# A change to a kernel

A Trainium2 kernel in Tile for eight cores. Each change is traced through the code before it is run; then its result is given, and at the end why.

## The inputs

From the reference program:

~~~python
kernel_name = 'mk_adaln_ffn_d1_seqx_r4_d07a2f'
~~~

The reference program's inputs, by name, type and shape, before any split over the cores:

~~~text
x: bfloat16 [64, 64, 1024]
cond_512: bfloat16 [64, 128]
L0_cond_weights: bfloat16 [4, 64, 64, 3]
L0_cond_biases: bfloat16 [4, 64]
L0_cond_mod_w: bfloat16 [4, 64, 128]
L0_cond_mod_b: bfloat16 [4, 64]
L0_ffn_W_up: bfloat16 [1024, 1024]
L0_ffn_gate_w: bfloat16 [4, 1024]
L0_ffn_expert_bias: bfloat16 [4]
L0_ffn_lora_A: bfloat16 [4, 8, 1024]
L0_ffn_lora_B: bfloat16 [4, 1024, 8]
~~~

## The kernel

This version passes the check below. Lines that stand in the diff are not repeated here, as marked.

~~~python
import math
from concourse import mybir, bass
from concourse.masks import make_identity
from concourse.libnrt import (
    PhysicalAddress, get_dma_mask_from_physical, logical_to_physical_core_id)
F32 = mybir.dt.float32
BF = mybir.dt.bfloat16
H = mybir.dt.float16
U32 = mybir.dt.uint32
ALU = mybir.AluOpType
ACT = mybir.ActivationFunctionType
AX = mybir.AxisListType
B, C, L, NP = 8, 64, 1024, 4
SC = 1.0 / 24.0
EPS = 1e-8
CORES = ("core_a", "core_b", "hbm")
def input_shard_spec():
    return {"x": (CORES, None, None), "cond_512": (CORES, None)}
def kernel(tc, ins, outs):
    nc = tc.nc
    V, S, G, T, SP = nc.vector, nc.scalar, nc.gpsimd, nc.tensor, nc.sync
    x, cond = ins["x"], ins["cond_512"]
    w, bias = ins["L0_cond_weights"], ins["L0_cond_biases"]
    mw, mb = ins["L0_cond_mod_w"], ins["L0_cond_mod_b"]
    wup, gw = ins["L0_ffn_W_up"], ins["L0_ffn_gate_w"]
    eb, la, lb = ins["L0_ffn_expert_bias"], ins["L0_ffn_lora_A"], ins["L0_ffn_lora_B"]
    out = outs[0].rearrange("b t h -> (b t) h")
    with (
# ... lines 29 to 35 stand in the diff
    ):
        lo, hi = slice(0, 64), slice(64, 128)
        half = (lo, hi)
        def bank():
            return PC.tile([128, 512], F32, name="pc")
        DUM = K.tile([1, 8], F32, name="DUM")
        V.memset(DUM[:], 1.0)
        S.sqrt(DUM[:], DUM[:])
        WN = K.tile([128, 2, 64, 3], BF, name="WN")
        SP.dma_start(out=WN[lo], in_=w[0:2].rearrange("t o i k -> o t (i k)"))
        SP.dma_start(out=WN[hi], in_=w[2:4].rearrange("t o i k -> o t (i k)"))
        MW = K.tile([128, 2, 128], BF, name="MW")
        SP.dma_start(out=MW[:], in_=mw.rearrange("l i d -> (l i) d").rearrange("(t p) d -> p t d", t=2))
        CN = K.tile([8, 128], BF, name="CN")
        S.dma_start(out=CN[:], in_=cond[:, :])
        RB = K.tile([8, 64], BF, name="RB")
        S.dma_start(out=RB[0:4], in_=mb[:, :])
        S.dma_start(out=RB[4:8], in_=bias[:, :])
        ZW = K.tile([128, 256], BF, name="ZW")
        V.memset(ZW[:], 0.0)
        XW = K.tile([64, 2, B, 8], BF, name="XW")
        V.memset(XW[:], 0.0)
        IB = K.tile([128, 128], BF, name="IB")
        make_identity(nc, IB[:])
        WR = K.tile([128, 64, 3], BF, name="WR")
        G.dma_start(out=WR[lo], in_=w[2])
        G.dma_start(out=WR[hi], in_=w[0])
        XN = K.tile([128, NP, 1032], BF, name="XN")
        xv = x.rearrange("b c l -> (b c) l").rearrange("(p q) l -> q p l", p=NP)
        G.dma_start(out=XN[:, 0, 4:1028], in_=xv[:, 0])
        G.dma_start(out=XW[:, 0, :, 1:8], in_=x[:, :, 0:7].rearrange("b c l -> c b l"))
        G.dma_start(out=XW[:, 1, :, 0:7], in_=x[:, :, 1017:1024].rearrange("b c l -> c b l"))
        GAN = K.tile([36, 1024], BF, name="GAN")
# ... lines 69 to 74 stand in the diff
        wps = PX.tile([128, 512], F32, name="px")
        def warm(n):
            for _ in range(n):
                T.matmul(wps[:, 0:256], ZW[:, 0:128], ZW[:], start=True, stop=True)
        ONE = K.tile([1, 128], BF, name="ONE")
        V.memset(ONE[:], 1.0)
        V.memset(XN[:, :, 0:4], 0.0)
        V.memset(XN[:, :, 1028:1032], 0.0)
        IH = K.tile([128, 128], H, name="IH")
# ... lines 84 to 91 stand in the diff
        ZMS = [K.tile([128, 128], H, name=f"ZM{i}") for i in range(2)]
        for t in ZMS:
            V.memset(t[:], 0.0)
        CA = K.tile([128, 6, 64], F32, name="CA")
        V.memset(CA[:, 3:6], 0.0)
        XFA = K.tile([128, 2, 64], BF, name="XFA")
        XFB = K.tile([128, 2, 64], BF, name="XFB")
        V.memset(XFA[:], 0.0)
        V.memset(XFB[:], 0.0)
        def win(name, P_, n, dt=H):
            v = n + 1
            s = 8 * v
            t = K.tile([P_, 2 * (s + 1) + 2], dt, name=name)
            V.memset(t[:], 0.0)
            wv = t[:, 1:1 + 2 * s].rearrange("p (w b v) -> p w b v", w=2, b=8)[:, :, :, 0:n - 1]
            rv = (t[:, 0:2 * (s + 1)].rearrange("p (w r) -> p w r", w=2)[:, :, 0:s]
                  .rearrange("p w (b v) -> p w b v", b=8)[:, :, :, 0:n])
            return wv, rv
        X1w, X1r = win("X1", 64, 7)
        Zw, Zr = win("Z", 128, 6)
        Yw, Yr = win("Y", 128, 5)
        LBT = K.tile([128, 1024], BF, name="LBT")
        V.memset(LBT[:], 0.0)
        warm(11)
        SQ = K.tile([128, 2, 64, 3], BF, name="SQ")
        S.activation(out=SQ[:], in_=WN[:], func=ACT.Square)
        MT = K.tile([128, 4, 64], BF, name="MT")
        CT = K.tile([128, 8], BF, name="CT")
        p = bank()
        for u in range(3):
            for k in range(3):
                for r in range(2):
                    n = 2 * u + r
                    ks = [q for q in range(3) if 0 <= n - q <= 3]
                    if k in ks:
                        T.matmul(p[half[r], u * 128:(u + 1) * 128], WN[:, 1, :, k],
                                 (IB if n - k in (0, 3) else I3)[:], start=k == ks[0], stop=k == ks[-1],
                                 skip_group_check=True)
        pv = p[:, 0:384].rearrange("p (u l o) -> p u l o", u=3, l=2)
        W1T = K.tile([128, 3, 64], H, name="W1T")
        W3T = K.tile([128, 3, 64], H, name="W3T")
        S.copy(W3T[:], pv[:, :, 1])
        p = bank()
        for t in range(2):
            T.matmul(p[:, t * 128:(t + 1) * 128], MW[:, t, :], IB[:], start=True, stop=True)
        T.matmul(p[:, 256:264], CN[:], IB[0:8, 0:8], start=True, stop=True)
        V.tensor_copy(out=MT[:].rearrange("p l i -> p (l i)"), in_=p[:, 0:256])
        V.tensor_copy(out=CT[:], in_=p[:, 256:264])
        p = bank()
        for t in range(2):
            for k in range(3):
                T.matmul(p[lo, t * 128:(t + 1) * 128], SQ[:, t, :, k], IB[:], start=k == 0, stop=k == 2)
        QT = K.tile([64, 2, 2, 64], BF, name="QT")
        S.copy(QT[:].rearrange("p t l o -> p (t l o)"), p[lo, 0:256])
        CV = K.tile([128, 6, 64], H, name="CV")
        wk = WN[:, 1].rearrange("p i k -> p k i")
        V.tensor_copy(out=CA[:, 0:3], in_=wk)
# ... lines 149 to 155 stand in the diff
            T.matmul(pr_[r], RB[:], sel, start=True, stop=False, skip_group_check=True)
            for l in range(4):
                T.matmul(pr_[r, l], MT[:, l], CT[:], start=False, stop=l == 3, skip_group_check=True)
        SB = K.tile([128, 8, 8], F32, name="SB")
# ... lines 160 to 166 stand in the diff
        pd = bank()
        for l in (2, 0, 1, 3):
            for r in half:
                T.matmul(pd[r, l * 8:l * 8 + 8], QT[:, l % 2, l // 2], S2[:, l], start=True, stop=True)
        DM = K.tile([128, 4, 8], F32, name="DM")
# ... lines 172 to 237 stand in the diff
                        T.matmul(pf[j][half[s], 64 * o0:64 * (o0 + e1 - e0 + 1)], lhs,
# ... lines 239 to 345 stand in the diff
            T.matmul(pw, wt[:], Zr[:, :, :, o:o + 4], start=n == 0, stop=n == 2)
        for n, wt in enumerate((CF, XFA, XFB)):
# ... lines 348 to 364 stand in the diff
                T.matmul(p[r, 256:264], W3T[:, t], YS[:], start=t == 0, stop=t == 2)
# ... lines 366 to 384 stand in the diff
        OB = [K.tile([128, n], BF, name=f"OB{c}") for c, (_, _, n) in enumerate(chunks)]
        def evac(pr, po):
            XC = W.tile([128, 2, 512], H, name="XC")
            b = 2 * pr
            S.activation(out=XC[:, 0], in_=po[0][:], func=ACT.Identity, bias=ob[:, b:b + 1], scale=osc[:, b:b + 1])
            V.tensor_scalar(out=XC[:, 1], in0=po[1][:], scalar1=osc[:, b + 1:b + 2], scalar2=ob[:, b + 1:b + 2],
                            op0=ALU.mult, op1=ALU.add)
            V.tensor_copy(out=XC[hi, :, 509:512], in_=ET[hi, b:b + 2])
            V.tensor_copy(out=XC[lo, :, 0:3], in_=ET[lo, b:b + 2])
            return XC
        def transp(XC):
            px = PX.tile([128, 2, 4, 128], H, name="px")
            XT = W.tile([128, 2, 4, 2, 64], H, name="XT")
# ... lines 398 to 403 stand in the diff
            return XT
# ... lines 405 to 423 stand in the diff
            T.transpose(pz[:], ZM[:], IH[:])
            ZT = W.tile([128, 128], H, name="ZT")
            V.tensor_copy(out=ZT[:], in_=pz[:])
            return ZT
        def ffn(pf, XT, c0, n, ks):
            for k in ks:
                T.matmul(pf[:, 0:n], XT[:, k // 4, k % 4], WT[:, k, c0:c0 + n], start=k == 0, stop=False)
        def finish_chunk(c, pf, ZT):
            pr, c0, n = chunks[c]
# ... lines 433 to 491 stand in the diff
        ov = out.rearrange("(r p t) h -> p t r h", r=8, p=NP)
        with tc.collective(replica_groups=[list(range(8))], shared_outs=[t[:] for t in LD],
                           sems=len(chunks)) as cc:
            for arm in tc.SwitchCoreId([mybir.EngineType.Pool, mybir.EngineType.SP]):
                rank = arm.logical % 8
                base = arm.logical - rank
                phys = [logical_to_physical_core_id(base + q, arm.node_id_4 & 1, trn_type="TRN2") for q in range(8)]
                if rank:
                    pa = PhysicalAddress.from_phys(phys[0])
                    mask = get_dma_mask_from_physical(arm.pa.phys, phys[0])
                    for c in range(len(chunks)):
                        cc.remote_dma(LD[c][:, rank - 1, :], OB[c][:], remote_sem=cc.sems[c],
                                      pid=pa.pnc, routing_id=pa.rid, dma_engine_mask=mask)
                else:
                    cc.wait_entry_barrier(synchronizes=[t[:] for t in LD])
                    n_inc = sum(bin(get_dma_mask_from_physical(q, phys[0])).count("1") for q in phys[1:])
                    for c, (pr, c0, n) in enumerate(chunks):
                        cs = slice(c0, c0 + n)
                        G.dma_start(out=ov[pr, :, 0, cs], in_=OB[c][:])
                        cc.wait_inc(cc.sems[c], n_inc, acquire=[LD[c][:]])
                        SP.dma_start(out=ov[pr, :, 1:8, cs], in_=LD[c][:])
~~~

## The check

Each version is built for the chip and then run in the instruction-level simulator with its race detector on. The run must end, and the outputs must be finite and agree with the reference within bounds. A version can fail by a data race, a semaphore race, a deadlock, NaN or inf, wrong values, a read of memory that it has not written, or a refusal by the build. The simulator fills memory that was never written with NaN and refuses most reads of bytes that still belong to an earlier tile. Tile gives a tile its slot at its first write; tiles of one tag take their slots in the order in which the code first writes them, while other ready work may be reordered; a deadlock over slots is found when the kernel is built.

## Change 1, to the kernel above

~~~diff
--- before.py
+++ after.py
@@ -29,7 +29,7 @@
         tc.sbuf_pool(name="cst", bufs=1) as K,
         tc.sbuf_pool(name="wrk", bufs=2) as W,
         tc.psum_pool(name="psC", bufs=3) as PC,
-        tc.psum_pool(name="psO", bufs=2) as PO,
+        tc.psum_pool(name="psA", bufs=2) as PA,
         tc.psum_pool(name="psX", bufs=1) as PX,
         tc.psum_pool(name="psF", bufs=2) as PF,
         tc.manual_schedule(),
@@ -69,6 +69,11 @@
         G.dma_start(out=GAN[0:4], in_=gw[:, :])
         G.dma_start(out=GAN[4:36], in_=la.rearrange("e r h -> (e r) h"))
         G.dma_start(out=XN[:, 1, 4:1028], in_=xv[:, 1])
+        LBN = K.tile([128, 4, 8, 8], BF, name="LBN")
+        G.dma_start(out=LBN[:].rearrange("p e t r -> p e (t r)"), in_=lb.rearrange("e (p t) r -> p e (t r)", t=8))
+        EB = K.tile([1, 8], BF, name="EB")
+        V.memset(EB[:], -3.0e38)
+        G.dma_start(out=EB[:, 0:4], in_=eb[:].unsqueeze(0))
         WT = K.tile([128, 8, 1024], BF, name="WT")
         for k in range(8):
             SP.dma_start_transpose(out=WT[:, k, :], in_=wup[:, k * 128:(k + 1) * 128])
@@ -84,8 +89,8 @@
         V.tensor_copy(out=IH[:], in_=IB[:])
         I3 = K.tile([128, 128], BF, name="I3")
         V.tensor_scalar(out=I3[:], in0=IB[:], scalar1=3.0, scalar2=None, op0=ALU.mult)
-        LGS = K.tile([128, 8], F32, name="LGS")
-        V.memset(LGS[:], -3.0e38)
+        GAT = K.tile([128, 8, 40], BF, name="GAT")
+        V.memset(GAT[:, :, 4:8], 0.0)
         AXT = [K.tile([128, 5, 64], H, name=f"AX{i}") for i in range(8)]
         for t in AXT:
             V.memset(t[:, 0:5:4], 0.0)
@@ -149,7 +154,12 @@
         for j, c in ((1, 3.0), (2, 3.0), (3, 1.0)):
             V.scalar_tensor_tensor(out=CA[:, j:j + 3], in0=wk, scalar=c, in1=CA[:, j:j + 3],
                                    op0=ALU.mult, op1=ALU.add)
-        p = PO.tile([128, 512], F32, name="po")
+        V.tensor_copy(out=CV[:], in_=CA[:])
+        IOT = K.tile([128, 4, 8], F32, name="IOT")
+        G.iota(IOT[:], pattern=[[1, 4], [0, 8]], base=0, channel_multiplier=0,
+               allow_small_or_imprecise_dtypes=True)
+        LBP = K.tile([128, 8, 4, 8], BF, name="LBP")
+        p = PA.tile([128, 512], F32, name="pa")
         pr_ = p[:, 0:64].rearrange("p (j b) -> p j b", j=8)
         sel = IB[0:8, 0:8].unsqueeze(2).broadcast_to([8, 8, 8])
         for r in half:
@@ -160,7 +170,7 @@
         V.tensor_copy(out=SB[:], in_=pr_)
         S2 = K.tile([64, 4, 8], BF, name="S2")
         V.tensor_tensor(out=S2[:], in0=SB[lo, 0:4], in1=SB[lo, 0:4], op=ALU.mult)
-        pw_ = PO.tile([128, 512], F32, name="po")
+        pw_ = PA.tile([128, 512], F32, name="pa")
         for k in range(3):
             for r in half:
                 T.matmul(pw_[r, k * 128:(k + 1) * 128], WN[:, 0, :, k], IB[:], start=True, stop=True)
@@ -172,66 +182,76 @@
         V.tensor_scalar(out=DM[:], in0=pd[:, 0:32].rearrange("p (a b) -> p a b", a=4),
                         scalar1=SC * SC, scalar2=EPS, op0=ALU.mult, op1=ALU.add)
         S.sqrt(DM[:], DM[:])
+        WF = K.tile([128, 3, 2, 64], BF, name="WF")
+        S.copy(WF[:].rearrange("p k l o -> p (k l o)"), pw_[:, 0:384])
+        CF = K.tile([128, 2, 64], BF, name="CF")
+        G.tensor_copy(out=CF[lo, 0], in_=WF[lo, 1, 1])
+        G.tensor_copy(out=CF[lo, 1], in_=WF[lo, 0, 1])
+        G.tensor_copy(out=CF[hi, 0], in_=WF[hi, 2, 1])
+        G.tensor_copy(out=CF[hi, 1], in_=WF[hi, 1, 1])
+        G.tensor_copy(out=XFA[hi, 0], in_=WF[hi, 0, 1])
+        G.tensor_copy(out=XFB[lo, 1], in_=WF[lo, 2, 1])
         C2 = K.tile([128, 2, 64], BF, name="C2")
         V.tensor_copy(out=C2[lo], in_=WR[lo, :, 1:3].rearrange("p i k -> p k i"))
         V.tensor_copy(out=C2[hi], in_=WN[hi, 0, :, 0:2].rearrange("p i k -> p k i"))
         V.reciprocal(DM[:, 2], DM[:, 2])
-        warm(7)
+        pgat = bank()
+        for k in range(8):
+            T.matmul(pgat[:, k * 36:(k + 1) * 36], GAN[:, k * 128:(k + 1) * 128], IB[0:36, 0:36],
+                     start=True, stop=True)
+        warm(6)
         def sb2(name, a, b, c, P_=128):
             t = K.tile([P_, 8], F32, name=name)
             V.scalar_tensor_tensor(out=t[:], in0=a, scalar=c, in1=b, op0=ALU.mult, op1=ALU.mult)
             return t
         asc = sb2("asc", DM[:, 2], SB[:, 3], 0.125)
         FS = [K.tile([128, 9, 64], H, name=f"FS{pr}") for pr in range(NP)]
-        def comp_ax(g, eng):
-            for i in range(4):
-                b = 4 * g + i
-                if eng[i] is S:
+        def comp_ax(pr):
+            for i, b in enumerate((2 * pr, 2 * pr + 1)):
+                if i:
                     S.mul(AXT[b][:, 1:4], W3T[:], asc[:, b:b + 1])
                 else:
-                    eng[i].tensor_scalar(out=AXT[b][:, 1:4], in0=W3T[:], scalar1=asc[:, b:b + 1], scalar2=None,
-                                         op0=ALU.mult)
-        def comp_g(g, bk, i2):
-            ii = (2 * i2, 2 * i2 + 1)
-            pgs = [bk() for _ in ii]
-            for i, pg in zip(ii, pgs):
-                T.matmul(pg[:, 0:320], C2[:], AXT[4 * g + i][:], start=True, stop=False, skip_group_check=True)
-            for i, pg in zip(ii, pgs):
-                T.matmul(pg[lo, 128:320], WN[hi, 0, :, 2], AXT[4 * g + i][hi, 1:4], start=False, stop=True,
+                    V.tensor_scalar(out=AXT[b][:, 1:4], in0=W3T[:], scalar1=asc[:, b:b + 1], scalar2=None,
+                                    op0=ALU.mult)
+        def comp_g(pr, bk):
+            pgs = [bk() for _ in range(2)]
+            for i, pg in enumerate(pgs):
+                T.matmul(pg[:, 0:320], C2[:], AXT[2 * pr + i][:], start=True, stop=False, skip_group_check=True)
+            for i, pg in enumerate(pgs):
+                T.matmul(pg[lo, 128:320], WN[hi, 0, :, 2], AXT[2 * pr + i][hi, 1:4], start=False, stop=True,
                          skip_group_check=True)
-                T.matmul(pg[hi, 0:192], WR[lo, :, 0], AXT[4 * g + i][lo, 1:4], start=False, stop=True,
+                T.matmul(pg[hi, 0:192], WR[lo, :, 0], AXT[2 * pr + i][lo, 1:4], start=False, stop=True,
                          skip_group_check=True)
             return pgs
-        def comp_gs(g, i2, pgs):
+        def comp_gs(pr, pgs):
             out_ = []
             for j, pg in enumerate(pgs):
-                i = 2 * i2 + j
-                b = 4 * g + i
-                GS = W.tile([128, 5, 64], H, name=f"GS{i}")
+                GS = W.tile([128, 5, 64], H, name=f"GS{j}")
                 (S.mul if j else V.tensor_scalar_mul)(GS[:].rearrange("p t o -> p (t o)"), pg[:, 0:320],
-                                                      gsc[:, b:b + 1])
+                                                      gsc[:, 2 * pr + j:2 * pr + j + 1])
                 out_.append(GS)
             return out_
-        def comp_h(g, j, GS):
+        def comp_h(pr, GS):
             ph = bank()
             for n, d in enumerate((0, -1, 1)):
                 for s in range(2):
-                    r = half[s ^ j]
+                    r = half[s ^ (pr == 3)]
                     T.matmul(ph[r, 64 * (d + 1):64 * (d + 6)], W1T[:, 1 - d], GS[s][:], start=n == 0,
                              stop=n == 2, skip_group_check=True)
             return ph
-        def comp_hs(g, j, ph):
-            HS = W.tile([128, 7, 64], H, name=f"HS{j}")
-            (V.tensor_scalar_mul if j else S.mul)(HS[:].rearrange("p t o -> p (t o)"), ph[:, 0:448],
-                                                  hsc[:, g, j:j + 1])
+        def comp_hs(pr, ph):
+            HS = W.tile([128, 7, 64], H, name=f"HS{pr % 2}")
+            hf = HS[:].rearrange("p t o -> p (t o)")
+            S.mul(hf[:, 0:192], ph[:, 0:192], hsc[:, pr:pr + 1])
+            V.tensor_scalar_mul(hf[:, 192:448], ph[:, 192:448], hsc[:, pr:pr + 1])
             return HS
-        def comp_f(g, HS, f):
+        def comp_f(prs, HS, f):
             u0, n_u, ks = ((-4, 5, (0, 1, 2)), (1, 4, (2, 1, 0)))[f]
-            pf = [bank() for _ in range(2)]
+            pf = [bank() for _ in prs]
             for n, k in enumerate(ks):
                 e0, e1 = max(u0 - (k - 1), -3), min(u0 + n_u - 1 - (k - 1), 3)
                 o0 = e0 + (k - 1) - u0
-                for j in range(2):
+                for j in range(len(prs)):
                     for s in range(2):
                         rh = s ^ j
                         lhs = WR[hi, :, k] if rh else WN[lo, 0, :, k]
@@ -239,107 +259,106 @@
                                  HS[j][half[rh], e0 + 3:e1 + 4],
                                  start=n == 0, stop=n == 2, skip_group_check=True)
             return pf
-        def comp_fs(g, f, pf):
+        def comp_fs(prs, f, pf):
             u0, n_u = ((-4, 5), (1, 4))[f]
-            for j in range(2):
-                pr = 2 * g + j
+            for j, pr in enumerate(prs):
                 dst = FS[pr][:, u0 + 4:u0 + 4 + n_u].rearrange("p t o -> p (t o)")
                 (S.mul if j ^ f else V.tensor_scalar_mul)(dst, pf[j][:, 0:64 * n_u], fsc[:, pr:pr + 1])
-        pobank = lambda: PO.tile([128, 512], F32, name="po")
+        pabank = lambda: PA.tile([128, 512], F32, name="pa")
         pfbank = lambda: PF.tile([128, 512], F32, name="pf")
-        comp_ax(0, (V, S, V, S))
-        gsc = sb2("gsc", SB[:, 1], SB[:, 2], SC)
-        V.tensor_copy(out=CV[:], in_=CA[:])
-        V.tensor_copy(out=W1T[:], in_=pv[:, :, 0])
-        WF = K.tile([128, 3, 2, 64], BF, name="WF")
-        S.copy(WF[:].rearrange("p k l o -> p (k l o)"), pw_[:, 0:384])
-        g01 = comp_g(0, pfbank, 0)
-        g23 = comp_g(0, bank, 1)
-        V.reciprocal(DM[:, 0:2], DM[:, 0:2])
-        hs0 = sb2("hs0", DM[:, 0], DM[:, 1], SC / 4)
-        GS01 = comp_gs(0, 0, g01)
-        hsc = K.tile([128, 2, 2], F32, name="hsc")
-        hv = hs0[:].rearrange("p (g a) -> p g a", a=4)
-        V.tensor_copy(out=hsc[lo], in_=hv[lo, :, 0:4:3])
-        V.tensor_copy(out=hsc[hi], in_=hv[hi, :, 1:3])
-        GS23 = comp_gs(0, 1, g23)
-        hA = comp_h(0, 0, GS01)
-        fsc = K.tile([128, NP], F32, name="fsc")
-        for s in range(2):
-            V.tensor_scalar(out=fsc[half[s]], in0=SB[half[s], 0, s::2], scalar1=SC, scalar2=None, op0=ALU.mult)
         def bcast(ap, n):
             return ap.unsqueeze(1).unsqueeze(3).broadcast_to([ap.shape[0], 2, 8, n])
         def stage(P_, n, pw, ps, scale, bvec, wv, sout, fix=None):
             t = W.tile([P_, 2, 8, n], F32, name=f"wt{n}")
-            V.tensor_tensor(out=t[:], in0=pw, in1=bcast(scale, n), op=ALU.mult)
+            E.tensor_tensor(out=t[:], in0=pw, in1=bcast(scale, n), op=ALU.mult)
             if sout is not None:
                 u = W.tile([P_, 8], F32, name="wst")
-                V.tensor_tensor(out=u[:], in0=ps, in1=scale, op=ALU.mult)
+                E.tensor_tensor(out=u[:], in0=ps, in1=scale, op=ALU.mult)
             if fix is not None:
                 fix(t)
             if sout is not None:
-                V.tensor_tensor(out=sout, in0=u[:], in1=bvec, op=ALU.add)
-            V.tensor_tensor(out=wv, in0=t[:], in1=bcast(bvec, n), op=ALU.add)
+                E.tensor_tensor(out=sout, in0=u[:], in1=bvec, op=ALU.add)
+            E.tensor_tensor(out=wv, in0=t[:], in1=bcast(bvec, n), op=ALU.add)
         def wview(p, P_, n):
             return p[0:P_, 0:16 * n].rearrange("p (w b n) -> p w b n", w=2, b=8)
+        def evec(name, op, a, b, P_=128, dt=F32):
+            t = K.tile([P_, 8], dt, name=name)
+            if op is None:
+                E.tensor_copy(out=t[:], in_=a)
+            elif isinstance(b, float):
+                E.tensor_scalar(out=t[:], in0=a, scalar1=b, scalar2=None, op0=op)
+            else:
+                E.tensor_tensor(out=t[:], in0=a, in1=b, op=op)
+            return t
+        E = G
+        comp_ax(0)
+        comp_ax(1)
+        V.reciprocal(DM[:, 0:2], DM[:, 0:2])
+        hs0 = sb2("hs0", DM[:, 0], DM[:, 1], SC / 4)
+        gsc = sb2("gsc", SB[:, 1], SB[:, 2], SC)
+        V.tensor_copy(out=W1T[:], in_=pv[:, :, 0])
         XS = K.tile([64, 2, B, 8], H, name="XS")
-        V.tensor_tensor(out=XS[:], in0=XW[:], in1=bcast(SB[lo, 0], 8), op=ALU.mult)
-        c1 = K.tile([64, 8], F32, name="c1")
-        V.tensor_tensor(out=c1[:], in0=SB[lo, 4], in1=DM[lo, 1], op=ALU.mult)
-        d01 = K.tile([64, 8], F32, name="d01")
-        V.tensor_scalar(out=d01[:], in0=hs0[lo], scalar1=4.0, scalar2=None, op0=ALU.mult)
-        X1S = K.tile([64, 8], H, name="X1S")
-        V.tensor_copy(out=X1S[:], in_=c1[:])
-        CF = K.tile([128, 2, 64], BF, name="CF")
-        G.tensor_copy(out=CF[lo, 0], in_=WF[lo, 1, 1])
-        G.tensor_copy(out=CF[lo, 1], in_=WF[lo, 0, 1])
-        G.tensor_copy(out=CF[hi, 0], in_=WF[hi, 2, 1])
-        G.tensor_copy(out=CF[hi, 1], in_=WF[hi, 1, 1])
-        G.tensor_copy(out=XFA[hi, 0], in_=WF[hi, 0, 1])
-        G.tensor_copy(out=XFB[lo, 1], in_=WF[lo, 2, 1])
-        EB = K.tile([1, 4], BF, name="EB")
-        G.dma_start(out=EB[:], in_=eb[:].unsqueeze(0))
-        LBN = K.tile([128, 4, 8, 8], BF, name="LBN")
-        G.dma_start(out=LBN[:].rearrange("p e t r -> p e (t r)"), in_=lb.rearrange("e (p t) r -> p e (t r)", t=8))
-        G.dma_start(out=XN[:, 2:4, 4:1028], in_=xv[:, 2:4])
-        IOT = K.tile([128, 4, 8], F32, name="IOT")
-        G.iota(IOT[:], pattern=[[1, 4], [0, 8]], base=0, channel_multiplier=0,
-               allow_small_or_imprecise_dtypes=True)
-        LBP = K.tile([128, 8, 4, 8], BF, name="LBP")
-        G.tensor_copy(out=LBP[:], in_=LBN[:].rearrange("p e t r -> p t e r"))
-        pL = PO.tile([128, 512], F32, name="po")
+        E.tensor_tensor(out=XS[:], in0=XW[:], in1=bcast(SB[lo, 0], 8), op=ALU.mult)
+        g0 = comp_g(0, pfbank)
+        g1 = comp_g(1, pabank)
+        GS0 = comp_gs(0, g0)
+        hsc = K.tile([128, NP], F32, name="hsc")
+        V.tensor_copy(out=hsc[lo, 0:3], in_=hs0[lo, 0:6:2])
+        V.tensor_copy(out=hsc[hi, 0:3], in_=hs0[hi, 1:6:2])
+        c1 = evec("c1", ALU.mult, SB[lo, 4], DM[lo, 1], 64)
+        d01 = evec("d01", ALU.mult, hs0[lo], 4.0, 64)
+        pL = PX.tile([128, 512], F32, name="px")
         pw = wview(pL, 64, 6)
         for k in range(3):
             T.matmul(pw, WF[lo, k, 0], XS[:, :, :, k:k + 6], start=k == 0, stop=k == 2)
-        hB = comp_h(0, 1, GS23)
         stage(64, 6, pw, None, d01[:], c1[:], X1w, None)
-        HSA = comp_hs(0, 0, hA)
-        HSB = comp_hs(0, 1, hB)
-        g4 = K.tile([128, 8], F32, name="g4")
-        V.tensor_scalar(out=g4[:], in0=gsc[:], scalar1=0.25, scalar2=None, op0=ALU.mult)
-        zb = K.tile([128, 8], F32, name="zb")
-        zq = K.tile([128, 8], F32, name="zq")
-        V.scalar_tensor_tensor(out=zb[:], in0=SB[:, 5], scalar=2.0, in1=SB[:, 2], op0=ALU.mult, op1=ALU.mult)
-        V.tensor_scalar(out=zq[:], in0=zb[:], scalar1=0.125, scalar2=None, op0=ALU.mult)
-        m3 = K.tile([128, 8], F32, name="m3")
-        V.tensor_scalar(out=m3[:], in0=asc[:], scalar1=8.0 * SC, scalar2=None, op0=ALU.mult)
-        b23 = K.tile([128, 8], F32, name="b23")
-        V.tensor_tensor(out=b23[:], in0=SB[:, 6], in1=SB[:, 3], op=ALU.mult)
-        def zfix(t):
-            V.tensor_tensor(out=t[lo, 0, :, 0], in0=t[lo, 0, :, 0], in1=zq[lo], op=ALU.subtract)
-            V.tensor_tensor(out=t[hi, 1, :, 4], in0=t[hi, 1, :, 4], in1=zq[hi], op=ALU.subtract)
-        pL = PO.tile([128, 512], F32, name="po")
+        X1S = evec("X1S", None, c1[:], None, 64, H)
+        h0 = comp_h(0, GS0)
+        GS1 = comp_gs(1, g1)
+        HS0 = comp_hs(0, h0)
+        h1 = comp_h(1, GS1)
+        pL = PX.tile([128, 512], F32, name="px")
         pw, p2 = wview(pL, 128, 5), pL[:, 256:264]
         for d in range(3):
             T.matmul(pw, CV[lo, 4 - 2 * d:6 - 2 * d, :], X1r[:, :, :, d:d + 5], start=d == 0, stop=d == 2)
         for d in range(3):
             T.matmul(p2, CV[lo, 4 - 2 * d:6 - 2 * d, :], X1S[:], start=d == 0, stop=d == 2)
+        g4 = evec("g4", ALU.mult, gsc[:], 0.25)
+        zb0 = evec("zb0", ALU.mult, SB[:, 5], 2.0)
+        zb = evec("zb", ALU.mult, zb0[:], SB[:, 2])
+        zq = evec("zq", ALU.mult, zb[:], 0.125)
+        def zfix(t):
+            E.tensor_tensor(out=t[lo, 0, :, 0], in0=t[lo, 0, :, 0], in1=zq[lo], op=ALU.subtract)
+            E.tensor_tensor(out=t[hi, 1, :, 4], in0=t[hi, 1, :, 4], in1=zq[hi], op=ALU.subtract)
         ZS = K.tile([128, 8], H, name="ZS")
         stage(128, 5, pw, p2, g4[:], zb[:], Zw, ZS[:], zfix)
-        f0 = comp_f(0, (HSA, HSB), 0)
-        comp_fs(0, 0, f0)
-        f1 = comp_f(0, (HSA, HSB), 1)
-        comp_fs(0, 1, f1)
+        m3 = evec("m3", ALU.mult, asc[:], 8.0 * SC)
+        b23 = evec("b23", ALU.mult, SB[:, 6], SB[:, 3])
+        G.tensor_copy(out=LBP[:], in_=LBN[:].rearrange("p e t r -> p t e r"))
+        E.tensor_copy(out=hsc[lo, 3:4], in_=hs0[lo, 7:8])
+        E.tensor_copy(out=hsc[hi, 3:4], in_=hs0[hi, 6:7])
+        fsc = K.tile([128, NP], F32, name="fsc")
+        for s in range(2):
+            V.tensor_scalar(out=fsc[half[s]], in0=SB[half[s], 0, s::2], scalar1=SC, scalar2=None, op0=ALU.mult)
+        fa = comp_f((0,), (HS0,), 0)
+        fb = comp_f((0,), (HS0,), 1)
+        comp_fs((0,), 0, fa)
+        comp_fs((0,), 1, fb)
+        HS1 = comp_hs(1, h1)
+        fa = comp_f((1,), (HS1,), 0)
+        comp_fs((1,), 0, fa)
+        def apply_mm(pr, us, po):
+            for u in us:
+                for s in range(2):
+                    r = half[s]
+                    for h in range(2):
+                        T.matmul(po[s][64 * h:64 * h + 64, :], FS[pr][r, u, :],
+                                 XN[r, pr, u + 512 * h:u + 512 * h + 512], start=u == 0, stop=u == 8)
+        po = [pfbank() for _ in range(2)]
+        apply_mm(0, range(0, 2), po)
+        fb = comp_f((1,), (HS1,), 1)
+        comp_fs((1,), 1, fb)
+        apply_mm(0, range(2, 4), po)
         pL = PX.tile([128, 512], F32, name="px")
         pw, p2 = wview(pL, 128, 4), pL[:, 256:264]
         for n, (wt, o) in enumerate(((CF, 1), (XFA, 0), (XFB, 2))):
@@ -348,17 +367,15 @@
             T.matmul(p2, wt[:], ZS[:], start=n == 0, stop=n == 2)
         YS = K.tile([128, 8], H, name="YS")
         stage(128, 4, pw, p2, m3[:], b23[:], Yw, YS[:])
-        def apply_mm(pr, us, po):
-            for u in us:
-                for s in range(2):
-                    r = half[s]
-                    for h in range(2):
-                        T.matmul(po[s][64 * h:64 * h + 64, :], FS[pr][r, u, :],
-                                 XN[r, pr, u + 512 * h:u + 512 * h + 512], start=u == 0, stop=u == 8)
-        po = [pobank() for _ in range(2)]
-        apply_mm(0, range(0, 6), po)
-        comp_ax(1, (V, S, V, S))
-        p = bank()
+        V.reciprocal(DM[:, 3], DM[:, 3])
+        osc = evec("osc", ALU.mult, DM[:, 3], SC)
+        e8 = evec("e8", ALU.mult, osc[:], 0.125)
+        apply_mm(0, range(4, 8), po)
+        comp_ax(2)
+        comp_ax(3)
+        S.copy(GAT[:, :, 0:4], pgat[:, 0:288].rearrange("p (k n) -> p k n", k=8)[:, :, 0:4])
+        S.copy(GAT[:, :, 8:40], pgat[:, 0:288].rearrange("p (k n) -> p k n", k=8)[:, :, 4:36])
+        p = PX.tile([128, 512], F32, name="px")
         for h in range(2):
             r = half[h]
             for t in range(3):
@@ -366,19 +383,15 @@
             for t in range(3):
                 T.matmul(p[r, 0:24].rearrange("p (b n) -> p b n", b=8), W3T[:, t], Yr[:, h, :, t:t + 3],
                          start=t == 0, stop=t == 2)
-        V.reciprocal(DM[:, 3], DM[:, 3])
-        osc = K.tile([128, 8], F32, name="osc")
-        V.tensor_scalar(out=osc[:], in0=DM[:, 3], scalar1=SC, scalar2=None, op0=ALU.mult)
-        e8 = K.tile([128, 8], F32, name="e8")
-        V.tensor_scalar(out=e8[:], in0=osc[:], scalar1=0.125, scalar2=None, op0=ALU.mult)
         ob = K.tile([128, 8], F32, name="ob")
-        V.tensor_tensor(out=ob[:], in0=p[:, 256:264], in1=e8[:], op=ALU.mult)
+        E.tensor_tensor(out=ob[:], in0=p[:, 256:264], in1=e8[:], op=ALU.mult)
+        E.tensor_tensor(out=ob[:], in0=ob[:], in1=SB[:, 7], op=ALU.add)
         ET = K.tile([128, 8, 3], F32, name="ET")
         b3 = lambda a: a.unsqueeze(2).broadcast_to([128, 8, 3])
-        V.tensor_tensor(out=ET[:], in0=p[:, 0:24].rearrange("p (b n) -> p b n", b=8), in1=b3(e8[:]), op=ALU.mult)
-        V.tensor_tensor(out=ob[:], in0=ob[:], in1=SB[:, 7], op=ALU.add)
-        V.tensor_tensor(out=ET[:], in0=ET[:], in1=b3(SB[:, 7]), op=ALU.add)
-        apply_mm(0, range(6, 9), po)
+        E.tensor_tensor(out=ET[:], in0=p[:, 0:24].rearrange("p (b n) -> p b n", b=8), in1=b3(e8[:]), op=ALU.mult)
+        E.tensor_tensor(out=ET[:], in0=ET[:], in1=b3(SB[:, 7]), op=ALU.add)
+        apply_mm(0, range(8, 9), po)
+        G.dma_start(out=XN[:, 2:4, 4:1028], in_=xv[:, 2:4])
         chunks = []
         for pr in range(NP):
             chunks += [(pr, 0, 512)] + ([(pr, 512, 512)] if pr < NP - 1 else [(pr, 512, 256), (pr, 768, 256)])
@@ -398,6 +411,7 @@
             for s in range(2):
                 for q in range(4):
                     T.transpose(px[:, s, q, :], XC[:, s, 128 * q:128 * q + 128], IH[:])
+            for s in range(2):
                 (S.copy if s else V.tensor_copy)(
                     XT[:, :, :, s, :].rearrange("p h q o -> p q h o"),
                     px[:, s].rearrange("p q (h o) -> p q h o", h=2))
@@ -405,19 +419,18 @@
         def gate(pr, XT):
             pg = bank()
             for k in range(8):
-                T.matmul(pg[:, 0:36], XT[:, k // 4, k % 4], GAT[:, k], start=k == 0, stop=False,
+                T.matmul(pg[:, 0:40], XT[:, k // 4, k % 4], GAT[:, k], start=k == 0, stop=False,
                          skip_group_check=True)
-            T.matmul(pg[:, 0:4], ONE[:], EB[:], start=False, stop=True, skip_group_check=True)
-            V.tensor_copy(out=LGS[:, 0:4], in_=pg[:, 0:4])
+            T.matmul(pg[:, 0:8], ONE[:], EB[:], start=False, stop=True, skip_group_check=True)
             m8 = W.tile([128, 8], F32, name="m8")
             i8 = W.tile([128, 8], U32, name="i8")
-            V.max(m8[:], LGS[:])
-            V.max_index(i8[:], m8[:], LGS[:])
+            V.max(m8[:], pg[:, 0:8])
+            V.max_index(i8[:], m8[:], pg[:, 0:8])
             ix = W.tile([128, 1], F32, name="ix")
             V.tensor_copy(out=ix[:], in_=i8[:, 0:1])
             ZM = ZMS[pr % 2]
             V.scalar_tensor_tensor(out=ZM[:, 0:32], in0=IOT[:].rearrange("p e r -> p (e r)"), scalar=ix[:],
-                                   in1=pg[:, 4:36], op0=ALU.is_equal, op1=ALU.mult)
+                                   in1=pg[:, 8:40], op0=ALU.is_equal, op1=ALU.mult)
             return ZM
         def ztr(ZM):
             pz = PC.tile([128, 128], H, name="pc")
@@ -433,59 +446,61 @@
             T.matmul(pf[:, 0:n], ZT[:], LBT[:, c0:c0 + n], start=False, stop=True)
             V.tensor_tensor(out=OB[c][:], in0=pf[:, 0:n], in1=XN[:, pr, 4 + c0:4 + c0 + n], op=ALU.add)
         XC = evac(0, po)
-        g01 = comp_g(1, pfbank, 0)
-        g23 = comp_g(1, bank, 1)
-        GS01 = comp_gs(1, 0, g01)
+        po = [pabank() for _ in range(2)]
+        apply_mm(1, range(0, 5), po)
         XT = transp(XC)
-        GS23 = comp_gs(1, 1, g23)
-        p = bank()
-        for k in range(8):
-            T.matmul(p[:, k * 36:(k + 1) * 36], GAN[:, k * 128:(k + 1) * 128], IB[0:36, 0:36],
-                     start=True, stop=True)
-        GAT = K.tile([128, 8, 36], BF, name="GAT")
-        S.copy(GAT[:], p[:, 0:288].rearrange("p (k n) -> p k n", k=8))
-        hA = comp_h(1, 0, GS01)
-        HSA = comp_hs(1, 0, hA)
-        hB = comp_h(1, 1, GS23)
+        apply_mm(1, range(5, 9), po)
         lbv = LBT[0:32].rearrange("p (q t) -> p q t", t=8)
         for pr in range(NP):
             last = pr == NP - 1
             ZM = gate(pr, XT)
             if pr == 0:
-                HSB = comp_hs(1, 1, hB)
+                XC = evac(1, po)
+                for h in range(2):
+                    p = bank()
+                    for t in range(4):
+                        T.matmul(p[0:32, t * 128:(t + 1) * 128], LBP[:, h * 4 + t], IB[:], start=True, stop=True)
+                    S.copy(lbv[:, :, 4 * h:4 * h + 4].rearrange("p q t -> p t q"),
+                           p[0:32, :].rearrange("p (t q) -> p t q", t=4))
             c = 2 * pr
             pf0 = pfbank()
             ffn(pf0, XT, 0, 512, range(0, 5))
             ZT = ztr(ZM)
             ffn(pf0, XT, 0, 512, range(5, 8))
             if pr == 0:
-                for h in range(2):
-                    p = bank()
-                    for t in range(4):
-                        T.matmul(p[0:32, t * 128:(t + 1) * 128], LBP[:, h * 4 + t], IB[:], start=True, stop=True)
-                    S.copy(lbv[:, :, 4 * h:4 * h + 4].rearrange("p q t -> p t q"),
-                           p[0:32, :].rearrange("p (t q) -> p t q", t=4))
-                f0 = comp_f(1, (HSA, HSB), 0)
-                comp_fs(1, 0, f0)
+                g2 = comp_g(2, bank)
+                GS2 = comp_gs(2, g2)
             finish_chunk(c, pf0, ZT)
-            if not last:
-                po = [pobank() for _ in range(2)]
+            if pr == 1:
+                fb = comp_f((2, 3), (HS2, HS3), 1)
+                comp_fs((2, 3), 1, fb)
+            if 1 <= pr < NP - 1:
+                po = [pabank() for _ in range(2)]
                 apply_mm(pr + 1, range(9), po)
                 XC = evac(pr + 1, po)
-                if pr == 0:
-                    f1 = comp_f(1, (HSA, HSB), 1)
-                    comp_fs(1, 1, f1)
+            if not last:
                 pf1 = pfbank()
                 ffn(pf1, XT, 512, 512, range(0, 5))
                 XTn = transp(XC)
+                if pr == 0:
+                    h2 = comp_h(2, GS2)
+                    HS2 = comp_hs(2, h2)
                 ffn(pf1, XT, 512, 512, range(5, 8))
+                if pr == 0:
+                    g3 = comp_g(3, bank)
+                    GS3 = comp_gs(3, g3)
                 finish_chunk(c + 1, pf1, ZT)
                 XT = XTn
+                if pr == 0:
+                    h3 = comp_h(3, GS3)
+                    HS3 = comp_hs(3, h3)
+                    fa = comp_f((2, 3), (HS2, HS3), 0)
+                    comp_fs((2, 3), 0, fa)
             else:
                 pf1 = pfbank()
                 ffn(pf1, XT, 512, 256, range(8))
                 finish_chunk(c + 1, pf1, ZT)
-                pf2 = pobank()
+                pf2 = pabank()
                 ffn(pf2, XT, 768, 256, range(8))
                 finish_chunk(c + 2, pf2, ZT)
         LD = [K.tile([128, 7, n], BF, name=f"LD{c}") for c, (_, _, n) in enumerate(chunks)]
~~~

### Trace

1. The diff in order.
 - Pools: `psO`/`PO` (2 slots) becomes `psA`/`PA` (2 slots).
 - `LBN` and `EB` load earlier on the gpsimd queue; `EB` grows to [1, 8] and is preset to -3.0e38.
 - `LGS` goes; `GAT` is declared early as [128, 8, 40], with columns 4:8 zeroed.
 - The `CV` copy, `IOT` and the `LBP` declaration move up; tiles `p` and `pw_` take tag `pa`.
 - `WF`, `CF`, `XFA`, `XFB` move up; `pgat` takes a `pc` slot; `warm(7)` becomes `warm(6)`.
 - `comp_*` now work by pair `pr` instead of by group `g`; `hsc` becomes [128, 4].
 - `stage`, `zfix` and the new `evec` issue on `E`, set by `E = G`; the `pL` tiles take tag `px`.
 - `apply_mm` is interleaved with the pair 0 and pair 1 work; `osc`, `e8`, `ob`, `ET` move to `E`.
 - `transp` separates its copies into a second loop; `gate` uses columns 0:8 and 8:40.
 - The main loop is reordered, with pairs 2 and 3 composed inside it.

2. PSUM size. Slots before: 3 + 2 + 1 + 2 = 8. After: the same 3 + 2 + 1 + 2 = 8. Each tile is [128, 512] F32, which is 2 KiB per partition, one bank. The `px` tile in `transp` is 2·4·128·2 = 2048 bytes. The total fills the 8 banks exactly, so there is room.

3. `EB`. Can the bias row be read before it is written? `V.memset(EB[:], -3.0e38)` covers columns 0:8, then `G.dma_start(out=EB[:, 0:4], ...)` overwrites 0:4. The two writes overlap in columns 0:4 of the same tile, so Tile orders them, and the later matmul follows both. The value lies inside bf16 range (about 3.39e38). Columns 4:8 of `pg` receive 0 from `GAT` plus -3.0e38, which is finite and loses every maximum. This closes on the memset line.

4. `GAT`. All 40 columns need writers. `V.memset(GAT[:, :, 4:8], 0.0)` covers 4:8; the first `S.copy` fills 0:4 from `pgat` columns 0:4 of each 36, and the second fills 8:40 from columns 4:36. 4 + 4 + 32 = 40. `in1=pg[:, 8:40]` in `gate` has 32 columns, matching `ZM[:, 0:32]`. Every byte has a writer before `gate`.

5. `pc` slots. `pgat` is held from before `warm(6)` until the copies that follow `comp_ax(3)`. Does anything between need a third free slot? The old `pv` bank is held until `V.tensor_copy(out=W1T[:], ...)`, and `pd` is released by the `DM` operation. Once those are gone, `h0` and `h1` take two slots beside `pgat`. `HS0` releases `h0`, so `fa` can take that slot. `fb` takes the slot of `h1` after `HS1`, or that of `fa` after `comp_fs((0,), 0, fa)`. Here `HS1` is written after `fb`, while `h1` still holds a slot, and `comp_fs` for `fa` is also written after `fb`. So at `fb` the tiles `pgat`, `h1` and `fa` are all live. That release depends on `comp_fs((0,), 0, fa)`, which runs on VectorE (`j ^ f` = 0) and needs only `fa` and `fsc`, both available before `fb`. TensorE waits and VectorE proceeds, so under allocation from a free pool no cycle forms.

6. `pa` and `pf` slots. `p` is released by the `SB` copy and `pw_` by the `WF` copy, then `g1` takes both `pa` slots. `g0` takes both `pf` slots; `comp_gs(0, g0)` releases them before `po = [pfbank() ...]`. `evac(0, po)` reads `po` before the first `pf0`. In the loop, `evac(1, po)` precedes the pr = 1 `pabank()` pair. The chain moves forward.

7. `hsc`. Columns 0:3: low from `hs0[lo, 0:6:2]` (0, 2, 4), high from `hs0[hi, 1:6:2]` (1, 3, 5). Column 3: low from 7, high from 6, agreeing with the swap `half[s ^ (pr == 3)]` in `comp_h`. In `comp_f((2, 3), ...)`, `rh = s ^ j` uses j = 1 for pair 3, the same swap. Pair 1 alone uses j = 0, unswapped, which matches. The values agree.

8. GpSimd operands. Which memory does each operation on `E` read? `E = G` is bound before the first `stage` call, and the closures read `E` when called. The diff prints no other assignment.
 - XS: `E.tensor_tensor(out=XS[:], in0=XW[:], in1=bcast(SB[lo, 0], 8), ...)` reads SBUF tiles only, which is legal.
 - The `evec` calls read `SB`, `DM`, `hs0`, `c1`, `gsc`, `asc`, `osc` and `zb0`, all SBUF.
 - First `stage` call: `pL = PX.tile([128, 512], F32, name="px")`, `pw = wview(pL, 64, 6)`, then `stage(64, 6, pw, None, ...)`. Inside it, `E.tensor_tensor(out=t[:], in0=pw, ...)` is a GpSimd instruction whose `in0` is the PSUM range `pL[0:64, 0:96]`.

9. Does a rule or an intervening copy save that line? `PX` is `tc.psum_pool(name="psX", bufs=1)`, so `pL` lies in PSUM. No SBUF copy stands between the matmuls into `pw` and this read. The removed form read `V.tensor_tensor(out=t[:], in0=pw, ...)`, where VectorE has a PSUM read port. The Trainium skill's page on PSUM says GpSimd has no PSUM read or write port and that any GpSimd operation with a PSUM operand fails the back end's verifier. Tile steers only `nc.any` operations away from this; here the engine is named explicitly. The suspicion does not close.

10. The same fault recurs: the second `stage` reads `pw` and `p2` of `pL` on `E`, the third does so again, and `E.tensor_tensor(out=ob[:], in0=p[:, 256:264], ...)` and the `ET` line read `p = PX.tile(...)`. None is conditional on a core or an iteration.

11. `transp` and `gate`, briefly. `transp` issues all eight transposes, then two copies; the data are unchanged. `V.max(m8[:], pg[:, 0:8])` takes a single PSUM input. `max_index` takes `m8` from SBUF and one PSUM operand, which the Trainium skill's page on PSUM allows. `ob` and `ET` are complete before `evac(0, po)`.

12. Weighing. The slot order in step 5 closes on VectorE being able to proceed; values and coverage close in steps 3, 4 and 7. The GpSimd reads of PSUM in steps 8 to 10 hold on every schedule and are met when the kernel is built, before any simulated instruction. The forecast is that the build refuses the kernel, with `in0=pw` in the first `stage` call the earliest offending operand.

Verdict before the run: the build refuses it (chance of passing: 4 in 100).

### Result

The version was refused by the build.

~~~text
ValueError: I-373 (InstTensorTensor): ins[0], tensor 'px_368', is in PSUM, which the Pool engine (nc.gpsimd) cannot read or write, and the compiler refuses it. Issue this instruction on nc.vector or nc.scalar, or give it a tensor in SBUF
~~~

## Trying a fix

Steps 8 to 10 found this fault. I-373 is the first `stage` call's `E.tensor_tensor(out=t[:], in0=pw, ...)`: `ins[0]` is `pw`, and `px_368` is its `pL` from `PX`. `E = G` makes Pool the reader. Binding `E` to VectorE cures every such line, including both other stages, `ob` and `ET`.

~~~diff
--- before.py
+++ after.py
@@ -291,5 +291,5 @@
                 E.tensor_tensor(out=t[:], in0=a, in1=b, op=op)
             return t
-        E = G
+        E = V
         comp_ax(0)
         comp_ax(1)
~~~

Every operation on `E` then runs on VectorE, which reads PSUM, and each has at most one PSUM tensor input. Printed operations left on `G` use SBUF. The new risk is a longer VectorE order ahead of `comp_fs((0,), 0, fa)`, which frees a `pc` slot for `fb`. Those added operations need only earlier TensorE matmuls, so no cycle appears. A slot deadlock hidden by the early refusal remains the main doubt, since `pgat`, `h1` and `fa` fill all three slots there. Chance of passing: 88 in 100.

The patched version passed the check.

The patched version passed, though not on a chip, so every printed GpSimd read of PSUM is gone and no slot deadlock was found. The patch cures the fault, but gives up all the change's GpSimd work on `E`, including SBUF operations: `XS`, the `evec` calls, `zfix`, the adds. Moving only the four PSUM-reading source lines to `V` is the narrower fix. "need only earlier TensorE matmuls" is false: `XS` reads the DMA-loaded `XW`.

## Why change 1 failed

The deciding rule is in the message and in the Trainium skill's PSUM page: GpSimd cannot access PSUM. Before the change every one of these reads was a `V.tensor_tensor`, and VectorE can read PSUM. Seven instructions break the rule: three from `in0=pw`, two from `in0=ps` (the first call passes `sout` as `None`), and one each for the `ob` and `ET` products.

On a chip. The build refuses this version, so no program exists and nothing reaches a chip.

The trace in hindsight. The forecast of a refusal was right. Steps 8 and 9 decided it, and step 10 lists the remaining places correctly. Step 2 is wrong that each tile is [128, 512] F32: `pz` in `ztr` is [128, 128] in `H`. It shares the tag `pc`, so the count of eight banks stands. The list of `evec` inputs in step 8 leaves out `zb`, which `zq` reads; it is in SBUF too. The patched version keeps the written order of the slot takers in steps 5 and 6, the `hsc` columns of step 7 and the `GAT` and `EB` layout of steps 3 and 4. It passed, so those doubts are settled for the simulator with this work on VectorE.

To carry over. When a change moves elementwise work to GpSimd through an engine variable, follow each operand of each moved instruction, through helper parameters and views, to its pool. An instruction with an operand in PSUM must stay on VectorE or ScalarE, or one of these must first copy that operand to SBUF.
